# A change to a kernel

A Trainium2 kernel in raw Bass. Each change is traced through the code before it is run; then its result is given, and at the end why.

## The inputs

From the reference program:

~~~python
kernel_name = 'mk_adj_resnorm_d4_adj_r2_a13b54'
~~~

The reference program's inputs, by name, type and shape:

~~~text
x: float32 [4096, 128]
adj: float32 [4096, 4096]
L0_gnn_t: float32 [1]
L0_gnn_alpha: float32 [1]
L0_gnn_W: float32 [128, 128]
L0_gnn_b: float32 [128]
L1_gnn_W_msg: float32 [128, 128]
L1_gnn_b_msg: float32 [128]
L1_gnn_W_ih: float32 [384, 128]
L1_gnn_W_hh: float32 [384, 128]
L1_gnn_b_ih: float32 [384]
L1_gnn_b_hh: float32 [384]
L2_gnn_weight: float32 [128, 128]
L2_gnn_att_src: float32 [1, 4, 32]
L2_gnn_att_dst: float32 [1, 4, 32]
L2_gnn_bias: float32 [128]
L3_gnn_W: float32 [128, 128]
L3_gnn_B: float32 [128]
L3_gnn_mu: float32 [1]
L3_gnn_sigma: float32 [1]
~~~

## The kernel

This version passes the check below. Parts that the changes do not touch are left out, as marked.

~~~python
import concourse.bass as bass
from concourse import mybir
from contextlib import ExitStack
P = 128
N = 4096
F = 128
NT = N // P
CH = 512
NCH = N // CH
TPC = CH // P
TPB = 4
NBLK = NT // TPB
BW = TPB * CH
RING = 4
HEADS = 4
FO = F // HEADS
NTAU = 4
KEPT = NBLK // 2
EPS = 1e-5
CUTOFF = 0.5
TINY = 2.0 ** -60
W0T, WMT, WIT, WHT, W2T, W2N, W3N, WEND = 0, 128, 256, 640, 1024, 1152, 1280, 1408
C_BM, C_BI, C_BH, C_AD, C_AS, C_DG, CEND = 0, 1, 4, 7, 8, 9, 41
R_B0, R_B2, R_B3, R_AL, R_MU, R_SG, REND = 0, 128, 256, 384, 385, 386, 387
LN_EXP = "natural_log_exp_and_others"
HEAD_ORDER = (3, 2, 1, 0)
MASKED = 3
LATE = NT - TPC
HALF = 2
ODD = NT // 2
EXTRA = (2, 10, 18, 26)
PLAIN = ((0, NT, 4), (6, NT, 8))
FRESH = (0, 2, 6)
STORED = (1, 3, 5, 7, 4)
EARLY = 4
NF = len(FRESH)
NS = len(STORED)
NM = NCH * NF
PER_L0, PER_L1, PER_L2, PER_L3 = 23, 21, 15, 18
def half_masked(nt):
    return nt % 2 == 1 or nt % NT in EXTRA
def block_order(c):
    return (1, 3, 5, 4, 0, 2, 6, 7) if c == 0 else tuple(range(NBLK))
def multiplied(c, b):
    return c * NBLK + block_order(c).index(b) + 1
def masked_squares(nt):
    return sum(1 + half_masked(i) for i in range(nt + 1))
def squares_before(nt):
    return masked_squares(nt - 1) if nt > 0 else -sum(1 + half_masked(i) for i in range(nt, 0))
class Order:
    def __init__(self, eng, sem):
        self.eng, self.sem, self.base, self.k = eng, sem, 0, 0
    def step(self, ins):
        ins.then_inc(self.sem, 1)
        self.k += 1
    def settle(self):
        self.eng.wait_ge(self.sem, self.base + self.k)
    def enter(self, c, first, per):
        self.start, self.per = self.base + self.k, per
        self.base, self.k = self.start + (c - first) * per, 0
    def leave(self, iterations):
        assert self.k == self.per, (self.k, self.per)
        self.base, self.k = self.start + iterations * self.per, 0
def gnn_layers_kernel(nc, adjT, adj, x_nat, x_T, wpack, cpack, rpack, out):
    fp32 = mybir.dt.float32
    ALU = mybir.AluOpType
    ACT = mybir.ActivationFunctionType
    ctx = ExitStack()
    with ctx:
        def sb(name, shape):
            return ctx.enter_context(nc.sbuf_tensor(name, shape, fp32))
        def sem(name):
            return ctx.enter_context(nc.semaphore(name))
        xa = sb("xa", [P, N])
        xb = sb("xb", [P, N])
        xt = sb("xt", [P, N])
# ... lines 77 to 82 left out
        inv = work[:, :].rearrange("p (s w) -> p s w", s=NBLK)
        kr = work[:, 0:KEPT * BW].rearrange("p (s w) -> p s w", s=KEPT)
        ky = work[:, KEPT * BW:].rearrange("p (s w) -> p s w", s=KEPT)
        s_dram = nc.dram_tensor("s_kept", (NCH * NS, P, BW), fp32).ap()
        v_dram = nc.dram_tensor("v_rows", (HEADS, N), fp32).ap()
# ... lines 88 to 92 left out
        ident = sb("ident", [P, P])
# ... lines 94 to 101 left out
        sdg = sb("sdg", [P, NT])
# ... lines 103 to 107 left out
        agg = sb("agg", [P, CH])
# ... lines 109 to 113 left out
        pre = sb("pre", [P, CH])
        stage = sb("stage", [P, CH])
        stageT = sb("stageT", [P, CH])
        st = sb("st", [P, TPC, 6])
# ... lines 118 to 120 left out
        lg = sb("lg", [P, TPC])
        y0 = sb("y0", [P, TPC])
        n1 = sb("n1", [P, TPC])
        n2 = sb("n2", [P, TPC])
        rs = sb("rs", [P, TPC])
        nm = sb("nm", [P, TPC])
# ... lines 127 to 141 left out
        ps = ctx.enter_context(nc.psum_tensor("ps", [P, 8, CH], fp32))
        bank = [ps[:, i, :] for i in range(8)]
# ... lines 144 to 146 left out
        l0_ve, l0_n2, l0_d = (bank[2][:, 80 + i * TPC:80 + (i + 1) * TPC] for i in range(3))
        l2_mv = bank[6][:, 0:2 * TPC].rearrange("p (t k) -> p t k", t=TPC)
        l2_ve, l2_n2 = (bank[6][:, 16 + i * TPC:16 + (i + 1) * TPC] for i in range(2))
        def tiles(ap):
            return ap.rearrange("p (t f) -> p t f", t=TPC)
        def by_head(ap):
            return ap.rearrange("p (a f) -> p a f", f=FO)
        def chunk(c):
            return bass.ds(c * CH, CH)
        def acc(c):
            return bank[7] if c % 2 else bank[0]
        def l0_acc(c):
            return bank[3] if c % 2 else bank[0]
        w0x = vnext[:, 0, 0:F]
        def with_logits(t0, t1, last):
            pair = ps[:, 6:8, 0:2 * (F + 2 * HEADS)] if last else ps[:, 1:3, 0:2 * (F + 2 * HEADS)]
            return pair.rearrange("p b (t k) -> p b t k", t=2)[:, :, :, t0:t1]
        def sum_bank(c):
            return bank[4 + c % 2]
        def fresh(m):
            return ring[:, m % RING, :, :].rearrange("p t q -> p (t q)")
        def sensed(m):
            return inv[:, FRESH[m % NF], :]
        s_wp, s_cp, s_rp, s_xt, s_xt_rest = (sem("in_" + n) for n in ("weights", "columns", "rows", "xT", "xT_rest"))
        x_parts = (0, N // 8, N // 4, N // 2, N)
        s_xa = [sem(f"in_x_{i}") for i in range(RING)]
        blk_in = [sem(f"block_in_{s}") for s in range(RING)]
        s_ident, s_ones, s_bc_ps, s_bc, s_att, s_wd_ps, s_wd, s_consts, s_dt, s_dy0, s_dy1, s_dsig, s_sdg = (
            sem(n) for n in ("ident", "ones", "rows_spread", "rows_kept", "att_masked", "wd_product", "wd_kept",
                             "consts", "diag_cut", "diag_seed", "diag_inverse", "diag_s", "diag_kept"))
        dve_order, act_order = sem("dve_order"), sem("act_order")
        l0_mult, l0_sum, l0_fold, l0_acc_taken, l0_deg, l0_proj, l0_var, l0_seed, l0_norm, l0_tr, \
            l0_xt_kept, l0_x_kept = (sem("l0_" + n) for n in (
                "block_multiplied", "block_summed", "rows_folded", "acc_taken", "degree", "projected",
                "variance", "rstd_seed", "normed", "transposed", "xT_kept", "x_kept"))
        kp_cut, kp_seed, kp_inv, kp_s = (sem("kept_" + n) for n in ("cut", "seed", "inverse", "s"))
        kp_out = [sem(f"kept_stored_{j}") for j in range(KEPT)]
        kp_in = [sem(f"kept_loaded_{j}") for j in range(NS)]
        l1_mult, l1_acc_taken, l1_msg_ps, l1_msg, l1_rz, l1_n_ps, l1_gates, l1_npre, l1_n, l1_pre, l1_pre_tr, l1_var, \
            l1_seed, l1_norm, l1_tr, l1_xt, l1_xt_kept, l1_x_kept, l1_g_ps, l1_exps, l1_g = (
                sem("l1_" + n) for n in (
                    "block_multiplied", "acc_taken", "message_product", "message", "rz_products", "n_products", "gates",
                    "n_argument", "n", "residual", "residual_transposed", "variance", "rstd_seed", "normed",
                    "transposed", "xT_staged", "xT_kept", "x_kept", "g_products", "exps", "g_kept"))
        l2_d, l2_vnext, l2_v, l2_tau, l2_sq_g, l2_low, l2_mult, l2_acc_taken, l2_tail_tr, l2_var, l2_seed, l2_rstd, \
            l2_norm, l2_tr, l2_xt, l2_x_kept, l2_h_ps, l2_h = (sem("l2_" + n) for n in (
                "d_spread", "v_next", "v_live", "tau", "squared_pool", "low_complete", "tile_multiplied",
                "acc_taken", "tail_transposed", "variance", "rstd_seed", "rstd", "normed", "transposed",
                "xT_staged", "x_kept", "h_product", "h_kept"))
        l2_den_read, l2_den_taken, l2_low_taken, l2_consts, l2_a_sq, l2_c_sq, l2_den_tr, l2_rden = (
            sem("l2_" + n) for n in ("denominators_read", "denominators_taken", "low_taken", "constants", "a_squared", "c_squared",
                                     "denominators_transposed", "denominators_inverted"))
        s_sel = sem("selections")
        l2_ready, l2_late = sem("l2_first_constants"), sem("l2_late_constants")
        l2_v_tr, l2_v_rows, l2_v_out, l2_v_in = (
            sem("l2_v_" + n) for n in ("transposed", "rows_kept", "stored", "loaded"))
        s_w0x = sem("first_weight_scaled")
        l0_copied, l0_sum_g, l0_added, l0_half, l0_rstd = (
            sem("l0_" + n) for n in ("block_copied", "blocks_summed_pool", "pool_sum_added", "rows_half", "rstd"))
        e_cut, e_seed, e_inv, e_s, e_out = (sem("early_" + n) for n in ("cut", "seed", "inverse", "s", "stored"))
        l3_cut, l3_seed, l3_inv, l3_s, l3_mult, l3_acc_taken, l3_tr, l3_var, l3_rseed, l3_norm, l3_stored = (
            sem("l3_" + n) for n in ("cut", "seed", "inverse", "s", "block_multiplied", "acc_taken", "transposed",
                                     "variance", "rstd_seed", "normed", "stored"))
        def block_loaded(eng, layer, c, b):
            eng.wait_ge(blk_in[b % RING], 16 * (NBLK // RING * (layer * NCH + c) + b // RING + 1))
        block = ctx.enter_context(nc.Block())
        @block.sync
        def _(sp):
            def load(src, c, b):
                sp.dma_start(ring[:, b % RING, :, :].rearrange("p t q -> p (t q)"),
                             src[bass.ds(c * NBLK + b, 1)].rearrange("a p w -> (a p) w")).then_inc(blk_in[b % RING], 16)
            for b in range(RING):
                q = slice(x_parts[b], x_parts[b + 1])
                sp.dma_start(xa[:, q], x_nat[:, q]).then_inc(s_xa[b], 16)
                load(adjT, 0, b)
            sp.dma_start(wp[:, :], wpack).then_inc(s_wp, 16)
            def summed(c, b):
                if b in (2, 3, 5):
                    sp.wait_ge(l0_sum_g, 2 * c + (2 if b == 5 else 1))
                elif b == 0:
                    sp.wait_ge(l0_copied, c + 1)
                else:
                    sp.wait_ge(l0_sum, 4 * c + {1: 1, 4: 2, 6: 3, 7: 4}[b])
                if b == EARLY:
                    sp.wait_ge(e_cut, c + 1)
            for k in range(RING, NCH * NBLK + RING):
# ... lines 233 to 235 left out
                if k == RING + 1:
                    sp.dma_start(xt[:, 0:2 * CH], x_T[:, 0:2 * CH]).then_inc(s_xt, 16)
            def layer1(c, b):
                if b % 2:
                    sp.wait_ge(kp_cut, c * NBLK + (b - RING + 1))
                sp.wait_ge(l1_mult, c * NBLK + (b - RING + 1))
                load(adjT, c, b)
# ... lines 243 to 252 left out
            def layer2(c, b):
                sp.wait_ge(l2_mult, c * NT + (b - RING + 1) * TPB)
                load(adj, c, b)
            def load_v(c):
                sp.wait_ge(l2_v, c * HEADS)
                sp.dma_start(vnext[:, :, :], v_dram[:, chunk(c)].unsqueeze(0).broadcast_to([P, HEADS, CH]))\
                    .then_inc(l2_v_in, 16)
# ... lines 260 to 270 left out
            def load_r(m):
                sp.dma_start(fresh(m), adjT[m // NF * NBLK + FRESH[m % NF]]).then_inc(blk_in[m % RING], 16)
            def load_s(c, b):
                sp.dma_start(inv[:, b, :], s_dram[c * NS + STORED.index(b)]).then_inc(kp_in[STORED.index(b)], 16)
            for m in range(RING - 1):
                sp.wait_ge(l2_mult, NCH * NT - (RING - 1 - m) * TPB)
                load_r(m)
            for j in range(KEPT):
# ... lines 279 to 282 left out
            load_s(0, 5)
            load_s(0, 4)
            sp.wait_ge(l2_mult, NCH * NT)
            load_s(0, 3)
            load_r(RING - 1)
            load_s(0, 7)
            def store(c):
                sp.wait_ge(l3_norm, c + 1)
                sp.dma_start(out[:, c * CH:(c + 1) * CH], stage[:, :]).then_inc(l3_stored, 16)
            for c in range(NCH):
                for b in range(NBLK):
                    if b in FRESH:
                        m = c * NF + FRESH.index(b)
                        if m + RING < NM:
                            sp.wait_ge(l3_inv, m + 1)
                            load_r(m + RING)
                    elif c + 1 < NCH:
                        sp.wait_ge(l3_mult, multiplied(c, b))
                        load_s(c + 1, b)
                if c > 0:
                    store(c - 1)
            store(NCH - 1)
            sp.wait_ge(l3_stored, 16 * NCH)
        @block.gpsimd
        def _(pool):
            nc.gpsimd.memset(ones[:, :], 1.0).then_inc(s_ones, 1)
            nc.gpsimd.memset(ident[:, :], 0.0).then_inc(s_ident, 1)
            pool.wait_ge(s_ident, 1)
            nc.gpsimd.affine_select(out=ident[:, :], in_=ident[:, :], compare_op=ALU.not_equal, fill=1.0,
                                    base=0, pattern=[[-1, P]], channel_multiplier=1).then_inc(s_ident, 1)
            add = nc.gpsimd.tensor_tensor
            def flat(slot):
                return ring[:, slot, :, :].rearrange("p t q -> p (t q)")
            for c in range(NCH):
                block_loaded(pool, 0, c, 2)
                block_loaded(pool, 0, c, 3)
                if c > 0:
                    pool.wait_ge(l0_fold, c)
                    pool.wait_ge(e_inv, c)
                add(total, flat(2), flat(3), ALU.add).then_inc(l0_sum_g, 1)
                block_loaded(pool, 0, c, 5)
                pool.wait_ge(l0_sum_g, 2 * c + 1)
                add(total, total, flat(1), ALU.add).then_inc(l0_sum_g, 1)
                pool.wait_ge(l0_sum, 4 * (c + 1))
                add(total[:, 0:2 * CH], total[:, 0:2 * CH], total[:, 2 * CH:4 * CH], ALU.add).then_inc(l0_half, 1)
                pool.wait_ge(l0_half, c + 1)
                if c > 0:
                    pool.wait_ge(l0_deg, c)
                add(rows[:, :], total[:, 0:CH], total[:, CH:2 * CH], ALU.add).then_inc(l0_fold, 1)
            def l1_keep_x(c):
                pool.wait_ge(l1_norm, c + 1)
                nc.gpsimd.tensor_tensor(tiles(xa[:, chunk(c)]), tiles(stage[:, :]),
                                        bc[:, R_B2:R_B2 + F].unsqueeze(1).broadcast_to([P, TPC, F]), ALU.add)\
                    .then_inc(l1_x_kept, 1)
            with pool.Fori(0, NCH - 1) as c:
                l1_keep_x(c)
            def square(c, first=False):
                for nt in range(NT):
                    k = 2 if half_masked(nt) else 3
                    pool.wait_ge(l2_tau, (c * NT + (nt + 1)) * HEADS)
                    if first and nt < NTAU:
                        pool.wait_ge(kp_out[nt], 16 * NCH)
                    else:
                        pool.wait_ge(l2_mult, c * NT + (nt - NTAU + 1))
                    a = ring[:, nt // TPB % RING, nt % TPB, :]
                    nc.gpsimd.tensor_tensor(tau2[:, nt % NTAU, 0:k, :], tau[:, nt % NTAU, 0:k, :],
                                            a.unsqueeze(1).broadcast_to([P, k, CH]), ALU.mult).then_inc(l2_sq_g, 1)
                    if first and nt == 0:
                        l1_keep_x(NCH - 1)
            square(0, first=True)
            with pool.Fori(1, NCH) as c:
                square(c)
        @block.tensor
        def _(pe):
            mm = nc.tensor.matmul
            def transpose(dst, src_, done):
                for t in range(TPC):
                    last = nc.tensor.transpose(dst[:, t * P:(t + 1) * P], src_[:, t * P:(t + 1) * P], ident[:, :])
                last.then_inc(done, 1)
            def spread_rows():
                pe.wait_ge(s_rp, 16)
                pe.wait_ge(s_ones, 1)
                mm(bank[1][:, 0:REND], ones[0:1, :], rp[0:1, :], start=True, stop=True).then_inc(s_bc_ps, 1)
            def setup():
                pe.wait_ge(s_wp, 16)
                pe.wait_ge(s_att, 1)
                mm(bank[2], wp[:, W2N:W2N + F], attd[:, :, :].rearrange("p h m -> p (h m)"), start=True, stop=True)
                mm(bank[3][:, 0:2 * HEADS], wp[:, W2N:W2N + F], atts[:, :], start=True, stop=True).then_inc(s_wd_ps, 1)
                pe.wait_ge(s_ident, 2)
            def products(to, x, b, done):
                for t in range(TPB):
                    jt = b * TPB + t
                    last = mm(to, x[:, jt * P:(jt + 1) * P], ring[:, b % RING, t, :],
                              start=(jt == 0), stop=(jt == NT - 1))
                last.then_inc(done, 1)
            def l0_degree(c):
                pe.wait_ge(l0_fold, c + 1)
                for t in range(TPC):
                    last = mm(bank[2][:, t:t + 1], rows[:, t * P:(t + 1) * P], ones[:, 0:1], start=True, stop=True)
                last.then_inc(l0_deg, 1)
# ... lines 383 to 396 left out
            def l0_transpose(c):
                pe.wait_ge(l0_norm, c + 1)
                transpose(bank[1], xb[:, c * CH:(c + 1) * CH], l0_tr)
# ... lines 400 to 422 left out
            def l2_spread(c, h, to):
                mm(to, wd[:, h, :], xt[:, chunk(c)], start=True, stop=True).then_inc(l2_d, 1)
            def l1_message(c):
                pe.wait_ge(l1_acc_taken, c + 1)
                mm(bank[3], wp[:, WMT:WMT + F], agg[:, :], start=True, stop=True).then_inc(l1_msg_ps, 1)
# ... lines 428 to 439 left out
            def l1_transpose_residual(c):
                pe.wait_ge(l1_pre, c + 1)
                transpose(bank[6], pre, l1_pre_tr)
            def l1_transpose(c):
                pe.wait_ge(l1_norm, c + 1)
                transpose(bank[6], stage, l1_tr)
            def l1_attend(c):
                pe.wait_ge(l1_xt, c + 1)
                wide = F + 2 * HEADS
                to = (bank[6], bank[7]) if c == NCH - 1 else (bank[1], bank[2])
                for t in range(TPC):
                    last = mm(to[t // 2][:, t % 2 * wide:(t % 2 + 1) * wide],
                              xt[:, c * CH + t * P:c * CH + (t + 1) * P], w2s, start=True, stop=True)
                last.then_inc(l1_g_ps, 1)
# ... lines 454 to 495 left out
            def l2_transpose_v():
                pe.wait_ge(l1_exps, 3 * NCH)
                for h in range(HEADS):
                    last = mm(bank[6][h * NT:(h + 1) * NT, 0:P], vm[:, :, h], ident[:, :], start=True, stop=True)
                last.then_inc(l2_v_tr, 1)
# ... lines 501 to 512 left out
            def l2_tail_numerators(c):
                pe.wait_ge(l2_rden, 2 * c + 2)
                transpose(bank[6], agg, l2_tail_tr)
            def l2_transpose(c):
                pe.wait_ge(l2_norm, c + 1)
                transpose(bank[6], stage, l2_tr)
            def l2_project(c):
                pe.wait_ge(l2_xt, c + 1)
                for t in range(TPC):
                    last = mm(bank[6][:, t * P:(t + 1) * P], stageT[:, t * P:(t + 1) * P], wp[:, W3N:W3N + F],
                              start=True, stop=True)
                last.then_inc(l2_h_ps, 1)
# ... lines 525 to 607 left out
            l2_num(NCH - 1, NT - 1, True)
            def l3_transpose(c):
                pe.wait_ge(l3_acc_taken, c + 1)
                if c > 0:
                    pe.wait_ge(l3_norm, c)
                transpose(bank[7], agg, l3_tr)
            def l3_block(c, b):
                order = block_order(c)
                if b in FRESH:
                    pe.wait_ge(l3_s, c * NF + FRESH.index(b) + 1)
                else:
                    pe.wait_ge(kp_in[STORED.index(b)], 16 * (c + 1))
                for t in range(TPB):
                    jt = b * TPB + t
                    last = mm(sum_bank(c), xt[:, jt * P:(jt + 1) * P], inv[:, b, t * CH:(t + 1) * CH],
                              start=(b == order[0] and t == 0), stop=(b == order[-1] and t == TPB - 1))
                last.then_inc(l3_mult, 1)
            l2_tail_low(NCH - 1)
            for i, b in enumerate(block_order(0)):
                if i == NBLK - 1:
                    pe.wait_ge(l2_h, NCH)
                l3_block(0, b)
                if i == 0:
                    l2_tail_numerators(NCH - 1)
                if i == 3:
                    l2_transpose(NCH - 1)
                if i == 4:
                    l2_project(NCH - 1)
            for c in range(1, NCH):
                for b in block_order(c):
                    l3_block(c, b)
                    if b == 1:
                        l3_transpose(c - 1)
            l3_transpose(NCH - 1)
        @block.scalar
        def _(act):
            o = Order(act, act_order)
            fn = nc.scalar.activation
            act.dma_start(rp[:, :], rpack).then_inc(s_rp, 16)
            act.dma_start(cp[:, :], cpack).then_inc(s_cp, 16)
            act.preload_act_table_set(LN_EXP)
            def l0_copy(c):
                block_loaded(act, 0, c, 0)
                if c > 0:
                    act.wait_ge(l0_sum, 4 * c)
                fn(rowacc, ring[:, 0, :, :].rearrange("p t q -> p (t q)"), ACT.Copy).then_inc(l0_copied, 1)
            act.wait_ge(s_bc_ps, 1)
            fn(bc[:, :], bank[1][:, 0:REND], ACT.Copy).then_inc(s_bc, 1)
            act.wait_ge(s_consts, 1)
            act.wait_ge(s_dt, 1)
            o.step(fn(dtmp[:, 1, :], dtmp[:, 0, :], ACT.Ln, bias=tinyc))
            o.settle()
            fn(dtmp[:, 1, :], dtmp[:, 1, :], ACT.Exp, scale=-1.0).then_inc(s_dy0, 1)
            act.wait_ge(s_dy1, 1)
            o.step(fn(dtmp[:, 1, :], dtmp[:, 1, :], ACT.Square, bias=rmu))
            o.settle()
            fn(dtmp[:, 1, :], dtmp[:, 1, :], ACT.Exp, scale=nk).then_inc(s_dsig, 1)
            l0_copy(0)
            act.wait_ge(s_wd_ps, 1)
            fn(wd[:, :, :].rearrange("p h m -> p (h m)"), bank[2], ACT.Copy).then_inc(s_wd, 1)
            fn(ws, bank[3][:, 0:2 * HEADS], ACT.Copy).then_inc(s_wd, 1)
            fn(w0x, wp[:, W0T:W0T + F], ACT.Copy, scale=oma).then_inc(s_w0x, 1)
            act.dma_start(xt[:, 2 * CH:], x_T[:, 2 * CH:]).then_inc(s_xt_rest, 16)
            def rstd_seed(c, var, seed):
                act.wait_ge(var, c + 1)
                o.step(fn(lg[:, :], ve[:, :], ACT.Ln))
                o.settle()
                fn(y0[:, :], lg[:, :], ACT.Exp, scale=-0.5).then_inc(seed, 1)
            def l0_take(c, first=False):
                act.wait_ge(l0_mult, (c + 1) * NBLK)
                if not first:
                    act.wait_ge(l0_proj, c)
                fn(agg2[:, :], l0_acc(c), ACT.Copy, scale=bc[:, R_AL:R_AL + 1]).then_inc(l0_acc_taken, 1)
            def l0_rstd_seed(c):
                act.wait_ge(l0_var, c + 1)
                o.step(fn(lg[:, :], l0_ve, ACT.Ln))
                o.settle()
                o.step(fn(y0[:, :], lg[:, :], ACT.Exp, scale=-0.5))
                o.settle()
                fn(n1[:, :], y0[:, :], ACT.Square).then_inc(l0_seed, 1)
            def l0_normalise(c):
                act.wait_ge(l0_rstd, c + 1)
                for t in range(TPC):
                    last = fn(xb[:, c * CH + t * P:c * CH + (t + 1) * P], pre[:, t * P:(t + 1) * P], ACT.Identity,
                              scale=rs[:, t:t + 1], bias=nm[:, t:t + 1])
                last.then_inc(l0_norm, 1)
            def early_seed(c):
                act.wait_ge(e_cut, c + 1)
                if c > 0:
                    act.wait_ge(e_out, 16 * c)
                o.step(fn(ky_e, kr_e, ACT.Ln, bias=tinyc))
                o.settle()
                fn(ky_e, ky_e, ACT.Exp, scale=-1.0).then_inc(e_seed, 1)
            def early_sense(c):
                act.wait_ge(e_inv, c + 1)
                o.step(fn(ky_e, ky_e, ACT.Square, bias=rmu))
                o.settle()
                fn(ky_e, ky_e, ACT.Exp, scale=nk).then_inc(e_s, 1)
            def early_store(c):
                act.wait_ge(e_s, c + 1)
                act.dma_start(s_dram[c * NS + STORED.index(EARLY)], ky_e).then_inc(e_out, 16)
            def l0_keep_xt(c):
                act.wait_ge(l0_tr, c + 1)
                fn(xt[:, chunk(c)], bank[1], ACT.Copy).then_inc(l0_xt_kept, 1)
            early_seed(0)
            for c in range(1, NCH):
# ... lines 714 to 721 left out
            def kept_seed(c, j, fresh=False):
                act.wait_ge(kp_cut, c * NBLK + 2 * (j + 1))
                if not fresh:
                    act.wait_ge(kp_out[j], c * 16)
                o.step(fn(ky[:, j, :], kr[:, j, :], ACT.Ln, bias=tinyc))
                o.settle()
                fn(ky[:, j, :], ky[:, j, :], ACT.Exp, scale=-1.0).then_inc(kp_seed, 1)
            def kept_square(c, j):
                act.wait_ge(kp_inv, c * KEPT + (j + 1))
                o.step(fn(ky[:, j, :], ky[:, j, :], ACT.Square, bias=rmu))
            def kept_exp(c, j):
                o.settle()
                fn(ky[:, j, :], ky[:, j, :], ACT.Exp, scale=nk).then_inc(kp_s, 1)
            def kept_sense(c, j):
                kept_square(c, j)
                kept_exp(c, j)
            def kept_store(c, j):
                act.wait_ge(kp_s, c * KEPT + (j + 1))
                act.dma_start(s_dram[bass.ds(c * NS + j, 1)].rearrange("a p w -> (a p) w"), ky[:, j, :])\
                    .then_inc(kp_out[j], 16)
            def l2_exp(c, h, source, first=False):
                act.wait_ge(l2_d, c * HEADS + (h + 1))
                if h == 0 and not first:
                    act.wait_ge(l2_v, c * HEADS)
                fn(vnext[:, h, :], source, ACT.Exp, scale=0.8).then_inc(l2_vnext, 1)
            def l1_relu(c):
                act.wait_ge(l1_msg_ps, c + 1)
                fn(t0[:, :], bank[3], ACT.Relu, bias=cp[:, C_BM:C_BM + 1]).then_inc(l1_msg, 1)
            def l1_gate(c):
                act.wait_ge(l1_rz, c + 1)
                fn(t1[:, :], bank[2], ACT.Sigmoid, bias=br).then_inc(l1_gates, 1)
                fn(t2[:, :], bank[3], ACT.Sigmoid, bias=bz).then_inc(l1_gates, 1)
            def l1_candidate(c):
                act.wait_ge(l1_npre, c + 1)
                fn(t3[:, :], agg2[:, :], ACT.Tanh, bias=cp[:, C_BI + 2:C_BI + 3]).then_inc(l1_n, 1)
                act.preload_act_table_set(LN_EXP)
            def l1_keep_xt(c):
                act.wait_ge(l1_tr, c + 1)
                fn(xt[:, chunk(c)], bank[6], ACT.Copy).then_inc(l1_xt, 1)
            def l1_take(c):
                act.wait_ge(l1_mult, (c + 1) * NBLK)
                fn(agg[:, :], acc(c), ACT.Copy).then_inc(l1_acc_taken, 1)
            def l1_exp(c):
                act.wait_ge(l1_g_ps, c + 1)
                def at(x):
                    return x[:, c * TPC:(c + 1) * TPC, :].rearrange("p (b t) h -> p b t h", b=2)
# ... lines 768 to 840 left out
            def l2_live(c, first=False):
                for i, h in enumerate(HEAD_ORDER):
                    if not first:
                        act.wait_ge(l2_tau, (c * NT - 1) * HEADS + (i + 1))
                    if i == 0 and first:
                        act.wait_ge(l2_vnext, HEADS)
                    elif i == 0:
                        act.wait_ge(l2_v_in, 16 * c)
                    fn(bank[h], vnext[:, h, :], ACT.Copy).then_inc(l2_v, 1)
            def l2_keep_v():
                act.wait_ge(l2_v_tr, 1)
                fn(stageT[:, 0:P], bank[6][:, 0:P], ACT.Copy).then_inc(l2_v_rows, 1)
                act.wait_ge(l2_v_rows, 1)
                act.dma_start(v_dram.rearrange("h (t p) -> (h t) p", p=P), stageT[:, 0:P]).then_inc(l2_v_out, 16)
            def l2_take(c):
                act.wait_ge(l2_low, c + 1)
                fn(agg2[:, :], bank[5], ACT.Copy).then_inc(l2_den_taken, 1)
                fn(low[:, :], bank[7], ACT.Copy).then_inc(l2_low_taken, 1)
            def l2_take_numerators(c):
                act.wait_ge(l2_mult, (c + 1) * NT)
                fn(agg[:, :], bank[4], ACT.Copy).then_inc(l2_acc_taken, 1)
            def l2_normalise(c):
                act.wait_ge(l2_rstd, c + 1)
                for t in range(TPC):
                    last = fn(stage[:, t * P:(t + 1) * P], pre[:, t * P:(t + 1) * P], ACT.Identity,
                              scale=rs[:, t:t + 1], bias=nm[:, t:t + 1])
                last.then_inc(l2_norm, 1)
            def l2_rstd_seed(c, var=l2_var, seeded=l2_seed):
                act.wait_ge(var, c + 1)
                o.step(fn(lg[:, :], l2_ve, ACT.Ln))
                o.settle()
                o.step(fn(y0[:, :], lg[:, :], ACT.Exp, scale=-0.5))
                o.settle()
                fn(n1[:, :], y0[:, :], ACT.Square).then_inc(seeded, 1)
            def l2_keep_x(c):
                act.wait_ge(l2_norm, c + 1)
                fn(xb[:, chunk(c)], stage[:, :], ACT.Copy).then_inc(l2_x_kept, 1)
            def l2_keep_xt(c):
                act.wait_ge(l2_tr, c + 1)
                act.wait_ge(l2_v_out, 16)
                fn(stageT[:, :], bank[6], ACT.Copy).then_inc(l2_xt, 1)
            def l2_square_a(c, nt, first):
                if nt % TPB == 0:
                    block_loaded(act, 2, c, nt // TPB)
                if not (first and nt < NTAU):
                    act.wait_ge(l2_mult, c * NT + (nt - NTAU + 1))
                fn(a_sq[nt % NTAU][:, :], ring[:, nt // TPB % RING, nt % TPB, :], ACT.Square).then_inc(l2_a_sq, 1)
            def l2_square_masked(c, nt, first):
                slot = nt % NTAU
                if first and nt < NTAU:
                    act.wait_ge(kp_out[nt], 16 * NCH)
                act.wait_ge(l2_tau, (c * NT + nt) * HEADS + 1)
                fn(tau2[:, slot, MASKED, :], tau[:, slot, MASKED, :], ACT.Square).then_inc(l2_c_sq, 1)
                if half_masked(nt):
                    act.wait_ge(l2_tau, (c * NT + nt) * HEADS + 2)
                    fn(tau2[:, slot, HALF, :], tau[:, slot, HALF, :], ACT.Square).then_inc(l2_c_sq, 1)
            def l2_chunk(c, tail, prepare, first=False):
                l2_square_a(c, 0, first)
# ... lines 899 to 932 left out
            l2_chunk(NCH - 1, tail=True, prepare=False)
            def seed(m):
                c, y = m // NF, sensed(m)
                act.wait_ge(l3_cut, m + 1)
                if c > 0:
                    act.wait_ge(l3_mult, multiplied(c - 1, FRESH[m % NF]))
                o.step(fn(y, fresh(m), ACT.Ln, bias=tinyc))
                o.settle()
                fn(y, y, ACT.Exp, scale=-1.0).then_inc(l3_seed, 1)
            def sense(m):
                y = sensed(m)
                act.wait_ge(l3_inv, m + 1)
                o.step(fn(y, y, ACT.Square, bias=rmu))
                o.settle()
                fn(y, y, ACT.Exp, scale=nk).then_inc(l3_s, 1)
            def l3_take(c):
                act.wait_ge(l3_mult, (c + 1) * NBLK)
                fn(agg[:, :], sum_bank(c), ACT.Copy).then_inc(l3_acc_taken, 1)
            def l3_chunk(c, begin=0):
                for j in range(begin, NF):
                    m = c * NF + j
                    if c > 0 and j == NF - 2:
                        sense(m)
                        seed(m + 1)
                        continue
                    if m + 1 < NM:
                        seed(m + 1)
                    if c > 0 and j == NF - 1:
                        l2_rstd_seed(c - 1, l3_var, l3_rseed)
                    sense(m)
                    if c > 0 and j == 0:
                        l3_take(c - 1)
            l2_take(NCH - 1)
            l2_take_numerators(NCH - 1)
            seed(0)
            seed(1)
            sense(0)
            l2_rstd_seed(NCH - 1)
            l2_normalise(NCH - 1)
            seed(2)
            l2_keep_x(NCH - 1)
            l2_keep_xt(NCH - 1)
            sense(1)
            l3_chunk(0, begin=2)
            for c in range(1, NCH):
                l3_chunk(c)
            l3_take(NCH - 1)
            l2_rstd_seed(NCH - 1, l3_var, l3_rseed)
        @block.vector
        def _(dve):
            o = Order(dve, dve_order)
            v = nc.vector
            def step(ins):
                o.step(ins)
            def then(ins):
                o.step(ins)
                o.settle()
            def setup():
                then(v.memset(attd[:, :, :], 0.0))
                step(v.memset(atts[:, :], 0.0))
                then(v.memset(tinyc, TINY))
                dve.wait_ge(s_cp, 16)
                dve.wait_ge(s_ones, 1)
                for h in range(HEADS):
                    q = slice(h * FO, (h + 1) * FO)
                    step(v.tensor_scalar(attd[q, h, :], ones[q, :], cp[q, C_AD:C_AD + 1], None, ALU.mult))
                    step(v.tensor_copy(atts[q, h:h + 1], cp[q, C_AS:C_AS + 1]))
                    step(v.tensor_copy(atts[q, HEADS + h:HEADS + h + 1], cp[q, C_AD:C_AD + 1]))
                o.settle()
# ... lines 1002 to 1017 left out
                dve.wait_ge(s_dsig, 1)
                v.tensor_scalar(sdg[:, :], dtmp[:, 1, :], -1.0, None, ALU.mult).then_inc(s_sdg, 1)
            def variance(src, done):
                for t in range(TPC):
                    step(v.bn_stats(st[:, t, :], src[:, t * P:(t + 1) * P]))
# ... lines 1023 to 1030 left out
                v.tensor_tensor(ve[:, :], q, dif2, ALU.add).then_inc(done, 1)
            def rstd(seeded, c, done=None):
                dve.wait_ge(seeded, c + 1)
                then(v.tensor_tensor(n1[:, :], y0[:, :], y0[:, :], ALU.mult))
# ... lines 1035 to 1042 left out
                else:
                    ins.then_inc(done, 1)
            def normalise(src, done, to=stage):
                for t in range(TPC):
                    last = v.tensor_scalar(to[:, t * P:(t + 1) * P], src[:, t * P:(t + 1) * P],
                                           rs[:, t:t + 1], nm[:, t:t + 1], ALU.mult, ALU.add)
                last.then_inc(done, 1)
            def l0_residual(c):
# ... lines 1051 to 1070 left out
                o.settle()
                v.tensor_scalar(l0_ve, l0_mv[:, :, 1], EPS, None, ALU.add).then_inc(l0_var, 1)
            def l0_scale(c):
                dve.wait_ge(l0_seed, c + 1)
                then(v.scalar_tensor_tensor(out=l0_n2, in0=n1[:, :], scalar=-0.5, in1=l0_ve,
                                            op0=ALU.mult, op1=ALU.mult))
                then(v.scalar_tensor_tensor(out=rs[:, :], in0=l0_n2, scalar=1.5, in1=y0[:, :],
                                            op0=ALU.add, op1=ALU.mult))
                v.scalar_tensor_tensor(out=nm[:, :], in0=l0_mv[:, :, 0], scalar=-1.0, in1=rs[:, :],
                                       op0=ALU.mult, op1=ALU.mult).then_inc(l0_rstd, 1)
# ... lines 1081 to 1089 left out
            def l0_add_pool(c):
                dve.wait_ge(l0_sum_g, 2 * (c + 1))
                dve.wait_ge(l0_sum, 4 * c + 3)
                v.tensor_tensor(rowacc, rowacc, total, ALU.add).then_inc(l0_added, 1)
                dve.wait_ge(l0_added, c + 1)
            def early_cut(c):
                dve.wait_ge(l0_sum_g, 2 * (c + 1))
                a = ring[:, EARLY % RING, :, :].rearrange("p t q -> p (t q)")
                v.scalar_tensor_tensor(out=kr_e, in0=a, scalar=CUTOFF, in1=a, op0=ALU.is_lt, op1=ALU.mult)\
                    .then_inc(e_cut, 1)
            def early_refine(c):
                dve.wait_ge(e_seed, c + 1)
                then(v.tensor_tensor(kr_e, kr_e, ky_e, ALU.mult))
                v.scalar_tensor_tensor(out=ky_e, in0=kr_e, scalar=2.0, in1=ky_e, op0=ALU.subtract, op1=ALU.mult)\
                    .then_inc(e_inv, 1)
# ... lines 1105 to 1124 left out
            def l1_argument(c):
                dve.wait_ge(l1_gates, 2 * c + 1)
                dve.wait_ge(l1_n_ps, c + 1)
                then(v.scalar_tensor_tensor(out=pre[:, :], in0=bank[5], scalar=cp[:, C_BH + 2:C_BH + 3], in1=t1[:, :],
                                            op0=ALU.add, op1=ALU.mult))
                v.tensor_tensor(agg2[:, :], pre[:, :], bank[4], ALU.add).then_inc(l1_npre, 1)
            def l1_residual(c):
                dve.wait_ge(l1_n, c + 1)
                dve.wait_ge(l1_npre, c + 1)
                then(v.tensor_tensor(pre[:, :], xt[:, chunk(c)], t3[:, :], ALU.subtract))
                then(v.tensor_tensor(pre[:, :], pre[:, :], t2[:, :], ALU.mult))
                then(v.tensor_tensor(pre[:, :], pre[:, :], t3[:, :], ALU.add))
                v.tensor_tensor(pre[:, :], pre[:, :], xt[:, chunk(c)], ALU.add).then_inc(l1_pre, 1)
            def l1_variance(c):
                dve.wait_ge(l1_pre_tr, c + 1)
                variance(bank[6], l1_var)
            def l1_finish(c, first=False):
                rstd(l1_seed, c)
                if not first:
                    dve.wait_ge(l1_x_kept, c)
                    dve.wait_ge(l1_tr, c)
                normalise(bank[6], l1_norm)
# ... lines 1147 to 1162 left out
            def kept_cut(c, j, fresh=False):
                block_loaded(dve, 1, c, 2 * j + 1)
                if not fresh:
                    dve.wait_ge(kp_inv, c * KEPT + (j - KEPT + 1))
                a = ring[:, (2 * j + 1) % RING, :, :].rearrange("p t q -> p (t q)")
                v.scalar_tensor_tensor(out=kr[:, j, :], in0=a, scalar=CUTOFF, in1=a, op0=ALU.is_lt,
                                       op1=ALU.mult).then_inc(kp_cut, NBLK // KEPT)
            def kept_refine(c, j):
                dve.wait_ge(kp_seed, c * KEPT + (j + 1))
                then(v.tensor_tensor(kr[:, j, :], kr[:, j, :], ky[:, j, :], ALU.mult))
                v.scalar_tensor_tensor(out=ky[:, j, :], in0=kr[:, j, :], scalar=2.0, in1=ky[:, j, :],
                                       op0=ALU.subtract, op1=ALU.mult).then_inc(kp_inv, 1)
# ... lines 1175 to 1232 left out
            def l2_variance(src=pre):
                for t in range(TPC):
                    step(v.bn_stats(st[:, t, :], src[:, t * P:(t + 1) * P]))
            def l2_aggregate(done=l2_var):
                for t in range(TPC):
                    step(v.bn_aggr(l2_mv[:, t, :], st[:, t, :]))
                o.settle()
                v.tensor_scalar(l2_ve, l2_mv[:, :, 1], EPS, None, ALU.add).then_inc(done, 1)
            def l2_scale(c):
                dve.wait_ge(l2_seed, c + 1)
                shift().then_inc(l2_rstd, 1)
            def shift():
                then(v.scalar_tensor_tensor(out=l2_n2, in0=n1[:, :], scalar=-0.5, in1=l2_ve,
                                            op0=ALU.mult, op1=ALU.mult))
                then(v.scalar_tensor_tensor(out=rs[:, :], in0=l2_n2, scalar=1.5, in1=y0[:, :],
                                            op0=ALU.add, op1=ALU.mult))
                return v.scalar_tensor_tensor(out=nm[:, :], in0=l2_mv[:, :, 0], scalar=-1.0, in1=rs[:, :],
                                              op0=ALU.mult, op1=ALU.mult)
# ... lines 1251 to 1259 left out
            def l2_keep_h(c):
                dve.wait_ge(l2_h_ps, c + 1)
                v.tensor_tensor(tiles(xt[:, chunk(c)]), tiles(bank[6]),
                                bc[:, R_B3:R_B3 + F].unsqueeze(1).broadcast_to([P, TPC, F]), ALU.add)\
                    .then_inc(l2_h, 1)
# ... lines 1265 to 1299 left out
            def l2_columns():
# ... lines 1301 to 1304 left out
                v.tensor_tensor(wd_h[:, 1:LATE:2, 0:1], e_h, w_h, ALU.mult).then_inc(l2_consts, 1)
                v.tensor_scalar(wd_h[:, 1:LATE:2, 1:2], e_h, -1.0, None, ALU.mult).then_inc(l2_consts, 1)
                v.tensor_tensor(wd_m[:, 0:LATE, 0:1], e_m, w_m, ALU.mult).then_inc(l2_consts, 1)
                v.tensor_scalar(wd_m[:, 0:LATE, 1:2], e_m, -1.0, None, ALU.mult).then_inc(l2_consts, 1)
                v.memset(wd_m[:, :, 2:3], 0.0).then_inc(l2_consts, 1)
                v.memset(wd_a[:, :, 0:1], 0.0).then_inc(l2_consts, 1)
# ... lines 1311 to 1314 left out
                v.tensor_tensor(wd_h[:, x:LATE:d, 0:1], e_x, w_x, ALU.mult).then_inc(l2_consts, 1)
                v.tensor_scalar(wd_h[:, x:LATE:d, 1:2], e_x, -1.0, None, ALU.mult).then_inc(l2_consts, 1)
                v.tensor_copy(wd_a[:, x:LATE:d, 2:3], e_x).then_inc(l2_consts, 1)
                v.tensor_scalar(g_n[:, 0:LATE // 2, :], odd, -1.0, None, ALU.mult).then_inc(l2_consts, 1)
            def l2_weights():
                x, d = EXTRA[0], EXTRA[1] - EXTRA[0]
# ... lines 1321 to 1325 left out
                v.tensor_tensor(wgx[:, 0, :, :], g_x, w_x.broadcast_to([P, len(EXTRA), FO]), ALU.mult)\
                    .then_inc(l2_consts, 1)
                v.tensor_scalar(wgx[:, 1, :, :], g_x, -1.0, None, ALU.mult).then_inc(l2_consts, 1)
                v.memset(bank[5], 0.0).then_inc(l2_ready, 1)
            l1_attend(NCH - 2)
# ... lines 1331 to 1347 left out
            def cut(m):
                dve.wait_ge(blk_in[m % RING], 16 * (3 * NCH * NBLK // RING + m // RING + 1))
                r = fresh(m)
                v.scalar_tensor_tensor(out=r, in0=r, scalar=CUTOFF, in1=r, op0=ALU.is_lt, op1=ALU.mult)\
                    .then_inc(l3_cut, 1)
            def refine(m):
                r, y = fresh(m), sensed(m)
                dve.wait_ge(l3_seed, m + 1)
                then(v.tensor_tensor(r, r, y, ALU.mult))
                v.scalar_tensor_tensor(out=y, in0=r, scalar=2.0, in1=y, op0=ALU.subtract, op1=ALU.mult)\
                    .then_inc(l3_inv, 1)
            def l3_residual(c):
                dve.wait_ge(l3_tr, c + 1)
                for t in range(TPC):
                    q = slice(t * P, (t + 1) * P)
                    step(v.scalar_tensor_tensor(out=bank[7][:, q], in0=xt[:, c * CH + t * P:c * CH + (t + 1) * P],
                                                scalar=sdg[:, c * TPC + t:c * TPC + t + 1], in1=bank[7][:, q],
                                                op0=ALU.mult, op1=ALU.add))
                o.settle()
                dve.wait_ge(l2_x_kept, NCH)
                then(v.tensor_tensor(bank[7], bank[7], xb[:, c * CH:(c + 1) * CH], ALU.add))
                l2_variance(bank[7])
                o.settle()
                l2_aggregate(l3_var)
            def l3_finish(c):
                dve.wait_ge(l3_rseed, c + 1)
                then(shift())
                if c > 0:
                    dve.wait_ge(l3_stored, 16 * c)
                normalise(bank[7], l3_norm)
            cut(0)
            cut(1)
            cut(2)
            l2_invert(NCH - 1)
            refine(0)
            l2_combine(NCH - 1)
            o.settle()
            l2_aggregate()
            l2_scale(NCH - 1)
            refine(1)
            cut(3)
            refine(2)
            l2_keep_h(NCH - 1)
            cut(4)
            for m in range(3, NM):
                c, j = m // NF, m % NF
                refine(m)
                if m + 2 < NM:
                    cut(m + 2)
                if c > 0 and j == NF - 2:
                    l3_residual(c - 1)
                if c > 0 and j == NF - 1:
                    l3_finish(c - 1)
            l3_residual(NCH - 1)
            l3_finish(NCH - 1)
    return nc
_INS = ['adjT', 'adj', 'x_nat', 'x_T', 'wpack', 'cpack', 'rpack']
def kernel(**inputs):
    import numpy as _np
    import concourse.bacc as _bacc
    from concourse import mybir as _mybir
    from concourse.bass_utils import run_bass_kernel_spmd as _run
    a = {k: _np.asarray(v) for k, v in inputs.items()}
    adj, x = a['adj'], a['x']
    six = adj.reshape(NCH, CH, NBLK, TPB, P)
    arrays = {
        'adjT': six.transpose(0, 2, 4, 3, 1).reshape(NCH * NBLK, P, BW),
        'adj': adj.reshape(NBLK, TPB, P, NCH, CH).transpose(3, 0, 2, 1, 4).reshape(NCH * NBLK, P, BW),
        'x_nat': x.reshape(NT, P, F).transpose(1, 0, 2).reshape(P, N),
        'x_T': x.T,
        'wpack': _np.concatenate([a['L0_gnn_W'].T, a['L1_gnn_W_msg'].T, a['L1_gnn_W_ih'].T, a['L1_gnn_W_hh'].T,
                                  a['L2_gnn_weight'].T, a['L2_gnn_weight'], a['L3_gnn_W']], axis=1),
        'cpack': _np.concatenate([a['L1_gnn_b_msg'].reshape(1, F).T, a['L1_gnn_b_ih'].reshape(3, F).T,
                                  a['L1_gnn_b_hh'].reshape(3, F).T, a['L2_gnn_att_dst'].reshape(1, F).T,
                                  a['L2_gnn_att_src'].reshape(1, F).T,
                                  _np.diagonal(adj).reshape(NT, P).T], axis=1),
        'rpack': _np.concatenate([a['L0_gnn_b'], a['L2_gnn_bias'], a['L3_gnn_B'], a['L0_gnn_alpha'],
                                  a['L3_gnn_mu'], a['L3_gnn_sigma']]).reshape(1, REND),
    }
    nc = _bacc.Bacc("TRN2", target_bir_lowering=False, num_devices=1)
    dram, args = {}, []
    for name in _INS:
        v = _np.ascontiguousarray(arrays[name])
        dram[f"in_{name}_dram"] = v
        args.append(nc.dram_tensor(f"in_{name}_dram", v.shape, _mybir.dt.from_np(v.dtype), kind="ExternalInput").ap())
    args.append(nc.dram_tensor("out_0_dram", (P, N), _mybir.dt.from_np(_np.dtype('float32')), kind="ExternalOutput").ap())
    gnn_layers_kernel(nc, *args)
    r = _run(nc, [dram], core_ids=[0])
    return r.results[0]["out_0_dram"].reshape(P, NT, F).transpose(1, 0, 2).reshape(N, F)
~~~

## The check

Each version is built for the chip and then run in the instruction-level simulator with its race detector on. The run must end, and the outputs must be finite and agree with the reference within bounds. A version can fail by a data race, a semaphore race, a deadlock, NaN or inf, wrong values, a read of memory that it has not written, or a refusal by the build. The simulator fills memory that was never written with NaN and refuses most reads of bytes that still belong to an earlier tile.

## Change 1, to the kernel above

~~~diff
--- before.py
+++ after.py
@@ -165,6 +165,14 @@
             return bank[4 + c % 2]
         def fresh(m):
             return ring[:, m % RING, :, :].rearrange("p t q -> p (t q)")
+        def half(i):
+            return slice(i * CH // 2, (i + 1) * CH // 2)
+        def half_of(i, columns):
+            return columns[:, i * TPC // 2:(i + 1) * TPC // 2]
+        def half_sum(i):
+            return bank[5 - 2 * i]
+        def half_bank(i):
+            return bank[7 * i]
         def sensed(m):
             return inv[:, FRESH[m % NF], :]
         s_wp, s_cp, s_rp, s_xt, s_xt_rest = (sem("in_" + n) for n in ("weights", "columns", "rows", "xT", "xT_rest"))
@@ -204,6 +212,8 @@
         l0_copied, l0_sum_g, l0_added, l0_half, l0_rstd = (
             sem("l0_" + n) for n in ("block_copied", "blocks_summed_pool", "pool_sum_added", "rows_half", "rstd"))
         e_cut, e_seed, e_inv, e_s, e_out = (sem("early_" + n) for n in ("cut", "seed", "inverse", "s", "stored"))
+        half_mult, half_taken, half_tr, half_var, half_seed, half_norm = (
+            sem("l3_half_" + n) for n in ("multiplied", "taken", "transposed", "variance", "seed", "normalised"))
         l3_cut, l3_seed, l3_inv, l3_s, l3_mult, l3_acc_taken, l3_tr, l3_var, l3_rseed, l3_norm, l3_stored = (
             sem("l3_" + n) for n in ("cut", "seed", "inverse", "s", "block_multiplied", "acc_taken", "transposed",
                                      "variance", "rstd_seed", "normed", "stored"))
@@ -301,8 +311,12 @@
                         load_s(c + 1, b)
                 if c > 0:
                     store(c - 1)
-            store(NCH - 1)
-            sp.wait_ge(l3_stored, 16 * NCH)
+            for i in range(2):
+                q = half(i)
+                sp.wait_ge(half_norm, i + 1)
+                sp.dma_start(out[:, (NCH - 1) * CH + q.start:(NCH - 1) * CH + q.stop], stage[:, q])\
+                    .then_inc(l3_stored, 16)
+            sp.wait_ge(l3_stored, 16 * (NCH + 1))
         @block.gpsimd
         def _(pool):
             nc.gpsimd.memset(ones[:, :], 1.0).then_inc(s_ones, 1)
@@ -633,12 +647,38 @@
                     l2_transpose(NCH - 1)
                 if i == 4:
                     l2_project(NCH - 1)
+            def l3_last_block(b):
+                order = block_order(NCH - 1)
+                if b in FRESH:
+                    pe.wait_ge(l3_s, (NCH - 1) * NF + FRESH.index(b) + 1)
+                else:
+                    pe.wait_ge(kp_in[STORED.index(b)], 16 * NCH)
+                for i in range(2):
+                    q = half(i)
+                    for t in range(TPB):
+                        jt = b * TPB + t
+                        last = mm(half_sum(i)[:, q], xt[:, jt * P:(jt + 1) * P],
+                                  inv[:, b, t * CH + q.start:t * CH + q.stop],
+                                  start=(b == order[0] and t == 0), stop=(b == order[-1] and t == TPB - 1))
+                    if b == order[-1]:
+                        last.then_inc(half_mult, 1)
+            def l3_last_transpose(i):
+                pe.wait_ge(half_taken, i + 1)
+                if i == 1:
+                    pe.wait_ge(l3_norm, NCH - 1)
+                for t in range(i * TPC // 2, (i + 1) * TPC // 2):
+                    last = nc.tensor.transpose(half_bank(i)[:, t * P:(t + 1) * P], agg[:, t * P:(t + 1) * P], ident[:, :])
+                last.then_inc(half_tr, 1)
             for c in range(1, NCH):
                 for b in block_order(c):
-                    l3_block(c, b)
+                    if c == NCH - 1:
+                        l3_last_block(b)
+                    else:
+                        l3_block(c, b)
                     if b == 1:
                         l3_transpose(c - 1)
-            l3_transpose(NCH - 1)
+            l3_last_transpose(0)
+            l3_last_transpose(1)
         @block.scalar
         def _(act):
             o = Order(act, act_order)
@@ -976,8 +1016,20 @@
             l3_chunk(0, begin=2)
             for c in range(1, NCH):
                 l3_chunk(c)
-            l3_take(NCH - 1)
-            l2_rstd_seed(NCH - 1, l3_var, l3_rseed)
+            def half_take(i):
+                act.wait_ge(half_mult, i + 1)
+                fn(agg[:, half(i)], half_sum(i)[:, half(i)], ACT.Copy).then_inc(half_taken, 1)
+            def half_rstd_seed(i):
+                act.wait_ge(half_var, i + 1)
+                o.step(fn(half_of(i, lg), half_of(i, l2_ve), ACT.Ln))
+                o.settle()
+                o.step(fn(half_of(i, y0), half_of(i, lg), ACT.Exp, scale=-0.5))
+                o.settle()
+                fn(half_of(i, n1), half_of(i, y0), ACT.Square).then_inc(half_seed, 1)
+            half_take(0)
+            half_take(1)
+            half_rstd_seed(0)
+            half_rstd_seed(1)
         @block.vector
         def _(dve):
             o = Order(dve, dve_order)
@@ -1398,8 +1450,43 @@
                     l3_residual(c - 1)
                 if c > 0 and j == NF - 1:
                     l3_finish(c - 1)
-            l3_residual(NCH - 1)
-            l3_finish(NCH - 1)
+            def half_own():
+                dve.wait_ge(l2_norm, NCH)
+                for t in range(TPC):
+                    q = slice((NCH - 1) * CH + t * P, (NCH - 1) * CH + (t + 1) * P)
+                    at = (NCH - 1) * TPC + t
+                    step(v.scalar_tensor_tensor(out=pre[:, t * P:(t + 1) * P], in0=xt[:, q], scalar=sdg[:, at:at + 1],
+                                                in1=xb[:, q], op0=ALU.mult, op1=ALU.add))
+            def half_residual(i):
+                dve.wait_ge(half_tr, i + 1)
+                o.settle()
+                then(v.tensor_tensor(half_bank(i)[:, half(i)], half_bank(i)[:, half(i)], pre[:, half(i)], ALU.add))
+                for t in range(i * TPC // 2, (i + 1) * TPC // 2):
+                    step(v.bn_stats(st[:, t, :], half_bank(i)[:, t * P:(t + 1) * P]))
+                o.settle()
+                for t in range(i * TPC // 2, (i + 1) * TPC // 2):
+                    step(v.bn_aggr(l2_mv[:, t, :], st[:, t, :]))
+                o.settle()
+                v.tensor_scalar(half_of(i, l2_ve), half_of(i, l2_mv[:, :, 1]), EPS, None, ALU.add).then_inc(half_var, 1)
+            def half_finish(i):
+                dve.wait_ge(half_seed, i + 1)
+                then(v.scalar_tensor_tensor(out=half_of(i, l2_n2), in0=half_of(i, n1), scalar=-0.5,
+                                            in1=half_of(i, l2_ve), op0=ALU.mult, op1=ALU.mult))
+                then(v.scalar_tensor_tensor(out=half_of(i, rs), in0=half_of(i, l2_n2), scalar=1.5, in1=half_of(i, y0),
+                                            op0=ALU.add, op1=ALU.mult))
+                then(v.scalar_tensor_tensor(out=half_of(i, nm), in0=half_of(i, l2_mv[:, :, 0]), scalar=-1.0,
+                                            in1=half_of(i, rs), op0=ALU.mult, op1=ALU.mult))
+                if i == 0:
+                    dve.wait_ge(l3_stored, 16 * (NCH - 1))
+                for t in range(i * TPC // 2, (i + 1) * TPC // 2):
+                    last = v.tensor_scalar(stage[:, t * P:(t + 1) * P], half_bank(i)[:, t * P:(t + 1) * P],
+                                           rs[:, t:t + 1], nm[:, t:t + 1], ALU.mult, ALU.add)
+                last.then_inc(half_norm, 1)
+            half_own()
+            half_residual(0)
+            half_residual(1)
+            half_finish(0)
+            half_finish(1)
     return nc
 _INS = ['adjT', 'adj', 'x_nat', 'x_T', 'wpack', 'cpack', 'rpack']
 def kernel(**inputs):
~~~

### Trace

1. The diff, hunk by hunk.
- Helpers: `half(i)` gives columns 0:256 or 256:512. `half_of` gives columns 0:2 or 2:4 of the per-tile statistics. `half_sum` is bank 5 or 3, `half_bank` is bank 0 or 7.
- Six new semaphores, `half_mult` to `half_norm`.
- SP: the last store becomes two, and the closing wait becomes `16 * (NCH + 1)`.
- PE: chunk 7 goes through `l3_last_block`, and two half transposes replace `l3_transpose(7)`.
- ACT: `half_take` and `half_rstd_seed`, twice each, replace `l3_take(7)` and the seed.
- DVE: `half_own`, `half_residual` and `half_finish` replace the last residual and finish, using `pre`, `st`, bank 6 statistics, `rs`, `nm` and `stage`.

2. Semaphore supply. The printed declarations come to about 129, so six more give about 135. The Trainium skill's overview allows 256 per NeuronCore. No buffer is added.

3. Does the loss of `l3_mult` in chunk 7 starve a wait? SP waits on `multiplied(c, b)` only for c at most 6, whose largest value is 56. ACT's `seed` in chunk 7 waits on chunk 6, and `l3_take(6)` waits for 56. Chunks 0 to 6 supply 56. `l3_tr`, `l3_acc_taken` and `l3_norm` now end at 7, and no remaining wait asks for 8. Nothing starves.

4. The output counts. Stores 0 to 6 give `l3_stored` 112. `half_finish(0)` waits for 112 before either half of `stage` is rewritten. The half stores need `half_norm` 1 and 2, which come after that wait, so they cannot help meet it. Their two increments bring 144 = 16*9, the last wait. While store 0 reads `stage[:, 0:256]`, DVE writes 256:512, which is disjoint.

5. Matmul accumulation. For b=0, t=0, both halves start; for b=7, t=3, both stop. Half 0 goes to bank 5 columns 0:256, half 1 to bank 3 columns 256:512. The Trainium skill's PSUM page says the first matmul of a group clears the written bits of the whole bank. These groups have different banks, so neither clears the other. The moving slice for t=3, half 1 is 1792:2048, inside the 2048-wide `inv` row.

6. Are banks 5, 3 and 0 free? Bank 5 last held chunk 5, and PE passed `l3_acc_taken` 6 in `l3_transpose(5)` during chunk 6. Banks 0 and 3 last held printed layer 2 values that DVE read before its layer 3 refines. PE waits on `l3_s`, which follows those refines through ACT. Some layer 2 lines are left out, but all precede this point on their engines. This closes.

7. `agg`. `half_take(0)` waits for `half_mult` 1, issued with block 7, after PE's `l3_transpose(6)` following block 1. Half 0 of `agg` is therefore free. PE then waits for `half_taken` 1 or 2 before transposing tiles 0,1 or 2,3. ACT reads bank 5 while PE may still write bank 3, a different bank.

8. Transpose targets. Half 0 goes to bank 0; half 1 goes to bank 7 after `l3_norm` 7, so `l3_finish(6)` has finished reading bank 7. DVE on bank 0 can overlap PE on bank 7 without sharing a bank.

9. `half_own`. `pre` was last read by ACT's `l2_normalise(7)`, covered by `l2_norm` 8. `xb` was covered by `l2_x_kept` 8 in earlier residuals. `xt` chunk 7 was written under `l2_h`, which PE waited for before the transposes DVE later waited on. The four writes are steps and `half_residual(0)` settles. The add has one PSUM input, which is legal.

10. The statistics. `l2_mv`, `l2_ve` and `l2_n2` all lie in bank 6: columns 0:8, 16:20 and 20:24, on all 128 partitions. Which orders hold between ACT and DVE there? Before the change, DVE incremented `l3_var`, touched only SBUF, and waited for `l3_rseed` before it touched bank 6 again.

11. After the change, DVE runs `half_residual(0)` and raises `half_var` to 1. ACT then runs `fn(half_of(i, lg), half_of(i, l2_ve), ACT.Ln)`, reading bank 6 columns 16:18. DVE goes directly to `half_residual(1)`, whose only cross-engine wait is `half_tr` 2. It writes `l2_mv[:, 2:4, :]` by `bn_aggr` and `l2_ve` columns 18:20, bank 6 again, with no wait on `half_seed`. Bytes differ, the bank and quadrants do not, and nothing orders the pair. The add and two `bn_stats` in between may separate them in time, but not by a wait.

12. The second meeting is tighter. The `tensor_scalar` ending `half_residual(1)` raises `half_var` to 2. That releases ACT's `half_rstd_seed(1)`, whose Ln reads columns 18:20 of bank 6. DVE's next call is `half_finish(0)`, which waits only for `half_seed` 1 before it touches bank 6. ACT reached that value before its second Ln, probably while DVE was still on bank 7. DVE then reads `l2_ve` columns 16:18 and writes `l2_n2` in bank 6 as ACT reads the same bank. No wait by ACT on DVE's finish or by DVE on `half_seed` 2 separates them.

13. Do disjoint columns save it? The PSUM page of the Trainium skill says two different engines on one bank and quadrant at once raise a collision even at disjoint columns, and that such a pair must be guarded by bank. Every access here spans all four quadrants, so the quadrant exemption does not apply. The bytes themselves are consistent: each half's values are read after their own increment.

14. Remaining SBUF places. `y0`, `lg` and `n1` are split by columns: ACT writes 2:4 while DVE reads 0:2 of `y0` and `n1`. `rs` and `nm` are settled before use. No cycle of waits appears: PE half 1 needs `l3_norm` 7, which DVE gives before any half work. Values match the whole-chunk calculation, with the own term added in another order.

15. Weighing. Counts, values and termination hold. The one fault found is the unordered ACT and DVE use of bank 6, at step 11 and more tightly at step 12. No wait closes it, and the second meeting has both engines released by nearly the same event. The remaining doubt is whether the detector judges PSUM by bank or by bytes. The forecast is a PSUM bank conflict, reported as a data race.

Verdict before the run: it fails with a data race (chance of passing: 27 in 100).

### Result

The version failed with a data race.

~~~text
PsumBankConflict: PSUM bank conflict (core 0): DVE WRITE(ps) and the earlier Activation READ(ps) both use PSUM bank 6, partitions 0-31, and nothing orders them: the earlier instruction is Activation instruction #1320 and engine DVE is only synchronized with Activation instructions through #1319.
Prior Instruction I-8892 : ACT Activation wait:S[l3_half_variance]>=1 out=[dt.float32@lg_set:[[4, 128], [1, 2]]] in=[dt.float32@ps_set+3088:[[4096, 128], [1, 2]], 0, 1, 0] func=ActivationFunctionType.Ln  update:S[act_order]++1
Current Instruction I-10895 : DVE BNStatsAggregate wait:S[dve_order]>=630 out=[dt.float32@ps_set+3076:[[4096, 128], [1, 2]]] in=[dt.float32@st_set+12:[[24, 128], [1, 6]]]  update:S[dve_order]++1
~~~

## Trying a fix

Step 11 found it: `ps_set+3088` is ACT's first half Ln in bank 6, #1320; `ps_set+3076` is DVE's `bn_aggr` for tile 2. Steps 11 and 12 need ACT off bank 6 altogether, without serialising the halves: SBUF `ve` can carry the variance; its declaration is likely `[P, TPC]`.

~~~diff
--- before.py
+++ after.py
@@ -1022,5 +1022,5 @@
             def half_rstd_seed(i):
                 act.wait_ge(half_var, i + 1)
-                o.step(fn(half_of(i, lg), half_of(i, l2_ve), ACT.Ln))
+                o.step(fn(half_of(i, lg), half_of(i, ve), ACT.Ln))
                 o.settle()
                 o.step(fn(half_of(i, y0), half_of(i, lg), ACT.Exp, scale=-0.5))
@@ -1468,9 +1468,9 @@
                     step(v.bn_aggr(l2_mv[:, t, :], st[:, t, :]))
                 o.settle()
-                v.tensor_scalar(half_of(i, l2_ve), half_of(i, l2_mv[:, :, 1]), EPS, None, ALU.add).then_inc(half_var, 1)
+                v.tensor_scalar(half_of(i, ve), half_of(i, l2_mv[:, :, 1]), EPS, None, ALU.add).then_inc(half_var, 1)
             def half_finish(i):
                 dve.wait_ge(half_seed, i + 1)
                 then(v.scalar_tensor_tensor(out=half_of(i, l2_n2), in0=half_of(i, n1), scalar=-0.5,
-                                            in1=half_of(i, l2_ve), op0=ALU.mult, op1=ALU.mult))
+                                            in1=half_of(i, ve), op0=ALU.mult, op1=ALU.mult))
                 then(v.scalar_tensor_tensor(out=half_of(i, rs), in0=half_of(i, l2_n2), scalar=1.5, in1=half_of(i, y0),
                                             op0=ALU.add, op1=ALU.mult))
~~~

During the half statistics only DVE touches bank 6, so both meetings with ACT vanish. ACT reads `ve` columns 0:2 while DVE may write 2:4, disjoint SBUF bytes like the split `lg` and `y0`. Each half's columns are read after its own `half_var`. No count or space total changes. The remaining risks are the left-out declaration of `ve` and a later conflict that the first stop hid; both look small, so a pass is expected. Chance of passing: 88 in 100.

The patched version passed the check.

The patched version passed, so `ve` is wide enough for both halves, though its declaration is among the left-out lines; it was not run on a chip. The patch cures the fault: the variance crosses engines in SBUF, both halves keep their overlap, and no wait was added. In the try, "need ACT off bank 6 altogether" is too strong: only the unordered sharing of a bank and quadrant has to go. The printed half code shows no other place to mend.

## Why change 1 failed

The deciding rule is in both the message and the page that step 13 cites: two engines on one bank and quadrant need an order even when their columns differ. In the passing kernel, DVE raised `l3_var` and returned to bank 6 only after `l3_rseed`, which ACT raised after its read of `l2_ve`.

By that page, an overlap on trn2 raises `PSUM_COLLISION` and can corrupt the read. Whether these two short accesses overlap in time there is not run.

The trace in hindsight. The forecast before the run was right, and step 11 decided it with "no wait on `half_seed`". Step 10's columns hold.

Step 6 rested partly on left-out layer 2 lines for the last DVE reads of banks 0 and 3. Step 12's "probably while DVE was still on bank 7" was a timing guess.

Step 12's second pair, ACT's Ln of half 1 against DVE's `half_finish(0)`, was equally unordered. The patched version does not have it, since ACT's Ln now reads `ve` in SBUF. The result settles step 15's doubt: between two engines the check judges PSUM by bank and partitions, not by bytes.

To carry over. When work on a PSUM bank is split so that one engine starts the next part while another still uses the previous part, check that each cross-engine pair on a shared bank and quadrant is ordered by waits, directly or through a chain of them. Disjoint columns do not replace that order.
